# A change to a kernel

A Trainium2 kernel in raw Bass. Each change is traced through the code before it is run; then its result is given, and at the end why.

## The kernel

This version passes the check below. Parts that the changes do not touch are left out, as marked.

~~~python
from contextlib import ExitStack
import concourse.bass as bass
from concourse import mybir
P = 128
D = 256
DC = D // P
EPS = 1e-5
F32 = mybir.dt.float32
F32R = mybir.dt.float32r
BF16 = mybir.dt.bfloat16
U32 = mybir.dt.uint32
ALU = mybir.AluOpType
# ... lines 13 to 23 left out
    def sb(self, name, shape, dt=F32):
        return self.ctx.enter_context(self.nc.sbuf_tensor(f"{self.stage}_{name}", shape, dt))
    def ps(self, name, shape, dt=F32):
        return self.ctx.enter_context(self.nc.psum_tensor(f"{self.stage}_{name}", shape, dt))
    def sem(self, name):
        self.sems.append(self.nc.alloc_semaphore(name=f"{self.stage}_{name}"))
        return self.sems[-1]
BLOCK = 512
BLOCKS = 23
CONSTANTS = ("ident", "cols", "iota")
def stats_buffers(s, T):
    return dict(
        raw=s.sb("ln_raw", [P, T, 6]), tmp=s.sb("ln_tmp", [P, 4, T]), mean=s.sb("ln_mean", [P, T]),
        var=s.sb("ln_var", [P, T]), std=s.sb("ln_std", [P, T]), rstd=s.sb("ln_rstd", [P, T]),
        raw_done=s.sem("ln_raw_done"), step=s.sem("ln_step"), var_done=s.sem("ln_var_done"),
        std_done=s.sem("ln_std_done"), rstd_done=s.sem("ln_rstd_done"))
def dve_stats(dve, x, T, ln, arrived=None):
    if arrived:
        share = T // len(arrived)
        for t in range(T):
            if t % share == 0:
                dve.wait_ge(arrived[t // share], 16)
            dve.bn_stats(ln["raw"][:, t, :], x[:, t, :]).then_inc(ln["raw_done"], 1)
    else:
        unroll = 8
        with dve.Fori(0, T // unroll) as i:
            for k in range(unroll):
                dve.bn_stats(ln["raw"][:, i * unroll + k, :], x[:, i * unroll + k, :]).then_inc(ln["raw_done"], 1)
    raw, tmp, step = ln["raw"], ln["tmp"], ln["step"]
    mean_sum, mean_diff, dev_sum, diff_sq = (tmp[:, k, :] for k in range(4))
    dve.wait_ge(ln["raw_done"], T)
    dve.tensor_tensor(mean_sum, raw[:, :, 1], raw[:, :, 4], ALU.add).then_inc(step, 1)
# ... lines 56 to 58 left out
    dve.tensor_scalar(ln["mean"][:, :], mean_sum, 0.5, None, ALU.mult).then_inc(step, 1)
    dve.scalar_tensor_tensor(out=diff_sq, in0=mean_diff, scalar=0.25, in1=mean_diff,
                             op0=ALU.mult, op1=ALU.mult).then_inc(step, 1)
    dve.wait_ge(step, 5)
    dve.scalar_tensor_tensor(out=ln["var"][:, :], in0=dev_sum, scalar=1.0 / D, in1=diff_sq,
                             op0=ALU.mult, op1=ALU.add).then_inc(ln["var_done"], 1)
    dve.wait_ge(ln["std_done"], 1)
    dve.reciprocal(ln["rstd"][:, :], ln["std"][:, :]).then_inc(ln["rstd_done"], 1)
    dve.wait_ge(ln["rstd_done"], 1)
def act_std(act, ln, eps_col):
    act.wait_ge(ln["var_done"], 1)
    act.activation(ln["std"][:, :], ln["var"][:, :], ACT.Sqrt, bias=eps_col).then_inc(ln["std_done"], 1)
def dve_normalise(dve, out, x, ln, t):
    return dve.tensor_scalar(out, x[:, t, :], ln["mean"][:, bass.ds(t, 1)], ln["rstd"][:, bass.ds(t, 1)],
                             ALU.subtract, ALU.mult)
def load_x(sp, core, x_dram, x_in, const_dram, const_in):
    T = core["T"]
# ... lines 76 to 82 left out
def stage_route(nc, core, stage, x1, x2, xn, route, router, weights, load=None):
    T, x = core["T"], core["x"]
    RING = 4
    G = T // RING
    E = router["E"]
    with ExitStack() as ctx:
        s = Scope(nc, ctx, stage)
        ln = stats_buffers(s, T)
        tr = [s.ps(f"tr{k}", [P, DC, P]) for k in range(RING)]
        xn_ready, tr_done = s.sem("xn_ready"), s.sem("tr_done")
# ... lines 93 to 107 left out
        before = s.sb("before", [P, P])
# ... lines 109 to 111 left out
        slot = s.sb("slot", [P, 2, T])
# ... lines 113 to 161 left out
        def _(dve):
            dve_stats(dve, x, T, ln, x_in)
            if load:
                dve.wait_ge(const_in, 16 * len(CONSTANTS))
            for t in range(RING):
                dve_normalise(dve, xn[:, t, :], x, ln, t).then_inc(xn_ready, 1)
# ... lines 168 to 171 left out
            for t in range(T):
# ... lines 173 to 175 left out
                if t + RING < T:
                    dve_normalise(dve, xn[:, t + RING, :], x, ln, t + RING).then_inc(xn_ready, 1)
# ... lines 178 to 201 left out
            dve.tensor_scalar(route["share"][:, 0, :], half[:, :], 0.5, None, ALU.mult).then_inc(wstep, 1)
            dve.wait_ge(wstep, 4)
            dve.tensor_tensor(route["share"][:, 1, :], ex[:, :], route["share"][:, 0, :], ALU.mult).then_inc(wstep, 1)
# ... lines 205 to 207 left out
            n, shift = 1, 1
            while shift < T:
                a, b = run[(n - 1) % 2], run[n % 2]
                dve.wait_ge(sstep, n)
                dve.tensor_tensor(b[:, T:2 * T, :], a[:, T:2 * T, :], a[:, T - shift:2 * T - shift, :], ALU.add).then_inc(sstep, 1)
                n, shift = n + 1, shift * 2
# ... lines 214 to 216 left out
            dve.tensor_scalar(fills[:, :], iota[:, 0:E], float(BLOCK), None, ALU.mult).then_inc(sstep, 1)
# ... lines 218 to 225 left out
            for k, shift in enumerate((1, 2, 4)):
                a, b = ends[k % 2], ends[(k + 1) % 2]
                dve.wait_ge(sstep, n)
                dve.tensor_tensor(b[:, E:2 * E], a[:, E:2 * E], a[:, E - shift:2 * E - shift], ALU.add).then_inc(sstep, 1)
                n += 1
            dve.wait_ge(sstep, n)
            dve.tensor_scalar(base[:, :], ends[1][:, E - 1:2 * E - 1], float(BLOCK), None, ALU.mult).then_inc(sstep, 1)
# ... lines 233 to 239 left out
            for k in range(2):
                dve.tensor_tensor(pick[:, k, :, :], pick[:, k, :, :], at_slot[:, :, :], ALU.mult).then_inc(sstep, 1)
# ... lines 242 to 247 left out
            dve.tensor_copy(route["slot"][:, :, :], slot[:, :, :]).then_inc(sstep, 1)
        @block.scalar
        def _(act):
            if load:
                act.wait_ge(const_in, 16 * len(CONSTANTS))
            act_std(act, ln, core["cols"][:, 0:1])
# ... lines 254 to 257 left out
            for t in range(T):
                act.wait_ge(tr_done, t + 1)
# ... lines 260 to 266 left out
        def _(pe):
            def transposes(t):
                pe.wait_ge(xn_ready, t + 1)
                for c in range(DC):
                    mm = pe.transpose(tr[t % RING][:, c, :], xn[:, t, c * P:(c + 1) * P], core["ident"][:, :])
                mm.then_inc(tr_done, 1)
# ... lines 273 to 306 left out
def stage_experts(nc, core, stage, x1, x2, xn, route, first_up, first_dn, up_dram, dn_dram, NE, gather):
    T, x = core["T"], core["x"]
    F = up_dram.shape[2] // DC
    FT = F // P
    TT = BLOCK // P
    G = T // TT
    N = BLOCK
    slots_x, slots_y = route["slots_x"], route["slots_y"]
    with ExitStack() as ctx:
        s = Scope(nc, ctx, stage)
        (raw_up, _, up1, up2), (raw_dn, _, dn1, dn2) = first_up, first_dn
        h = s.sb("h", [P, FT, N])
        h1, h2 = s.sb("h1", [P, FT, N], F32R), s.sb("h2", [P, FT, N], F32R)
# ... lines 320 to 322 left out
        y_out = [xn[:, k * TT:(k + 1) * TT, :] for k in range(2)]
        RING = 8
        y_in = [xn[:, 2 * TT + 2 * k:2 * TT + 2 * k + 2, :] for k in range(RING)]
        hp = [s.ps(f"hp{f}", [P, N]) for f in range(FT)]
# ... lines 327 to 330 left out
        y_got = [s.sem(f"y_got{k}") for k in range(RING)]
        up1_done, up_split, dn1_done, dn_split = (s.sem(n) for n in ("up1_done", "up_split", "dn1_done", "dn_split"))
        hp_ready, act_done, h_split, yp_ready = (s.sem(n) for n in ("hp_ready", "act_done", "h_split", "yp_ready"))
        y_taken, tr_done, xb1_done, xb2_done = (s.sem(n) for n in ("y_taken", "tr_done", "xb1_done", "xb2_done"))
        half_added, added = s.sem("half_added"), s.sem("added")
        block = ctx.enter_context(nc.Block())
        @block.sync
        def _(sp):
            sp.wait_ge(scattered, 16 * 2 * T)
            def store(j):
                sp.wait_ge(y_taken, (G + j) * 2 + 2)
                out = slots_y[j * N:(j + 1) * N, :].rearrange("(t p) d -> p t d", p=P)
                sp.dma_start(out, y_out[j % 2]).then_inc(stored[j % 2], 16)
            for j in range(BLOCKS):
                e = sp.value_load(route["expert"][0:1, j:j + 1], min_val=0, max_val=NE - 2)
                if j >= 2:
                    sp.wait_ge(tr_done, j - 1)
# ... lines 348 to 351 left out
                sp.dma_start(raw_up[:, :], up_dram[bass.ds(e, 1), :, :].rearrange("e p n -> (e p) n")).then_inc(up_in, 16)
# ... lines 353 to 356 left out
                sp.dma_start(raw_dn[:, :], dn_dram[bass.ds(e, 1), :, :].rearrange("e p n -> (e p) n")).then_inc(dn_in, 16)
            store(BLOCKS - 2)
            store(BLOCKS - 1)
            if not gather:
# ... lines 361 to 363 left out
        def _(pool):
            for t in range(T):
                for k in range(2):
                    at = bass.IndirectOffsetOnAxis(ap=route["slot"][:, k, t:t + 1], axis=0)
                    pool.indirect_dma_start(slots_x[:, :], at, xn[:, t, :], None).then_inc(scattered, 16)
            for j in range(BLOCKS):
                n = G + j
                pool.wait_ge(up_in, 16 * (j + 1))
                pool.wait_ge(hp_ready, n * FT)
# ... lines 373 to 380 left out
            if gather:
                for k in range(2):
                    pool.wait_ge(stored[k], 16 * ((BLOCKS + 1 - k) // 2))
            for t in range(T if gather else 0):
                if t >= RING:
                    pool.wait_ge(added, t - RING + 1)
                for k in range(2):
                    at = bass.IndirectOffsetOnAxis(ap=route["slot"][:, k, t:t + 1], axis=0)
                    pool.indirect_dma_start(y_in[t % RING][:, k, :], None, slots_y[:, :], at).then_inc(y_got[t % RING], 16)
        @block.tensor
        def _(pe):
            def ups(n, parts, first):
                for f in range(FT):
                    if not first:
                        pe.wait_ge(act_done, n * FT + f + 1 - FT)
# ... lines 396 to 402 left out
            def down(t, f):
                for k, (a, b) in enumerate(((h1, dn1), (h1, dn2), (h2, dn1))):
                    mm = pe.matmul(yp[t // 2][:, t % 2, :], a[:, f, t * P:(t + 1) * P], b[:, f * D:(f + 1) * D],
                                   start=(f == 0 and k == 0), stop=(f == FT - 1 and k == 2))
                return mm
            def downs(n, first):
                for f in range(FT - 1):
                    pe.wait_ge(h_split, n * FT + f + 1)
# ... lines 411 to 414 left out
                pe.wait_ge(h_split, n * FT + FT)
                for u in range(2):
                    down(2 * u, FT - 1)
                for u in range(2):
                    for f in range(FT):
                        mm = down(2 * u + 1, f)
                    mm.then_inc(yp_ready, 1)
            def transposes(j, k):
# ... lines 423 to 428 left out
                mm.then_inc(tr_done, 1)
# ... lines 430 to 446 left out
        def _(act):
            def silus(n, first):
                for f in range(FT):
                    act.wait_ge(hp_ready, n * FT + f + 1)
                    if not first:
                        act.wait_ge(h_split, n * FT + f + 1 - FT)
                    act.activation(h[:, f, :], hp[f][:, :], ACT.Silu)
                    act.activation(h1[:, f, :], hp[f][:, :], ACT.Silu).then_inc(act_done, 1)
            def turned_out(j, k):
                act.wait_ge(tr_done, j + 1)
# ... lines 457 to 472 left out
        def _(dve):
            def splits(n):
                for f in range(FT):
                    dve.wait_ge(act_done, n * FT + f + 1)
# ... lines 477 to 482 left out
            for g in range(G):
                splits(g)
                for u in range(2):
                    dve.wait_ge(yp_ready, g * 2 + u + 1)
                    for i in range(2):
                        tile = x[:, g * TT + 2 * u + i, :]
                        mm = dve.scalar_tensor_tensor(out=tile, in0=yp[u][:, i, :], scalar=0.5, in1=tile,
                                                      op0=ALU.mult, op1=ALU.add)
# ... lines 491 to 496 left out
            for t in range(T if gather else 0):
                y = y_in[t % RING]
                dve.wait_ge(y_got[t % RING], 32 * (t // RING + 1))
                dve.scalar_tensor_tensor(out=y[:, 0, :], in0=y[:, 0, :], scalar=route["share"][:, 0, t:t + 1], in1=x[:, t, :],
                                         op0=ALU.mult, op1=ALU.add).then_inc(half_added, 1)
                dve.wait_ge(half_added, t + 1)
                dve.scalar_tensor_tensor(out=x[:, t, :], in0=y[:, 1, :], scalar=route["share"][:, 1, t:t + 1], in1=y[:, 0, :],
                                         op0=ALU.mult, op1=ALU.add).then_inc(added, 1)
def stage_spikes(nc, core, stage, x1, x2, fc, pj, out_dram=None, late=None):
    T, x = core["T"], core["x"]
    STEPS, BETA, THRESHOLD = 5, 0.9, 1.0
    F = fc[0].shape[1] // DC
    FT = F // P
    HT, UT = 4, 3
    TT = 4
    N = TT * P
    groups = [(t, TT) for t in range(0, T - TT, TT)] + [(T - TT, TT // 2), (T - TT // 2, TT // 2)]
    G = len(groups)
    L = 2 + 3 * (STEPS - 1)
    Y_READ = L - 3
    RING = 8
    EARLY = (3, 4, 6, 7)
# ... lines 519 to 530 stand in the diff
        h1, h2 = s.sb("h1", [P, HT, N], F32R), s.sb("h2", [P, HT, N], F32R)
        y, mem, leak, spk = (s.sb(n, [P, TT, D]) for n in ("y", "mem", "leak", "spk"))
        hp = [s.ps(f"hp{f}", [P, N]) for f in range(UT)]
        trp = s.ps("trp", [P, N])
        yp = [s.ps(f"yp{k}", [P, TT, D]) for k in range(2)]
        weights_in = [s.sem(f"weights_in{n}") for n in range(4)]
        cast_done, split_done = s.sem("cast_done"), s.sem("split_done")
        xn_ready, tr_done, x1_done, x2_done = (s.sem(n) for n in ("xn_ready", "tr_done", "x1_done", "x2_done"))
        hp_ready, relu_done, act_done, h_split = (s.sem(n) for n in ("hp_ready", "relu_done", "act_done", "h_split"))
        h_used, y_ready, neuron, stored = s.sem("h_used"), s.sem("y_ready"), s.sem("neuron"), s.sem("stored")
        block = ctx.enter_context(nc.Block())
        halves = []
        for half in range(2):
            for (w_raw, src, first, second), c in ((fc, DC), (pj, 1)):
                halves.append(tuple(w.rearrange("p (c n) -> p c n", c=c)[:, :, half * (DC * F // c // 2):(half + 1) * (DC * F // c // 2)]
                                    for w in (w_raw[:, :], src, first[:, :], second[:, :])))
        def turned(t):
            return [trp, *hp][t][:, 0:DC * P] if t < TT else trp[:, 0:DC * P]
        def columns(t):
            return slice(t % (2 * TT) * P, (t % (2 * TT) + 1) * P)
        def next_tile(g, f):
            k = f - (2 if g == 0 else 1)
            return groups[g + 1][0] + k if g + 1 < G and 0 <= k < groups[g + 1][1] else None
        @block.sync
        def _(sp):
            for n, (w_raw, src, _, _) in enumerate(halves):
                sp.dma_start(w_raw, src).then_inc(weights_in[n], 16)
            if out_dram is not None:
                ov = out_dram.rearrange("(t p) d -> p t d", p=P)
                for g, (at, tiles) in enumerate(groups):
# ... lines 561 to 564 left out
        def _(pe):
            def transposes(t):
                pe.wait_ge(xn_ready, t + 1)
                if t >= TT:
                    pe.wait_ge(x2_done, t)
                for c in range(DC):
                    mm = pe.transpose(turned(t)[:, c * P:(c + 1) * P], xn[:, t % TT, c * P:(c + 1) * P], core["ident"][:, :])
                mm.then_inc(tr_done, 1)
            def up(g, f):
                n = g * FT + f
                tile, tiles = groups[g]
# ... lines 576 to 591 left out
            def down(g, f):
                n = g * FT + f
# ... lines 594 to 598 left out
                for t in range(groups[g][1]):
                    for k, (a, b) in enumerate(((h1, pj[2]), (h1, pj[3]), (h2, pj[2]))):
                        mm = pe.matmul(yp[g % 2][:, t, :], a[:, f % HT, t * P:(t + 1) * P], b[:, f * D:(f + 1) * D],
                                       start=(f == 0 and k == 0 and t % 2 == 0), stop=(f == FT - 1 and k == 2),
# ... lines 603 to 605 left out
                transposes(t)
            up(0, 0)
            up(0, 1)
            for g in range(G):
                for f in range(FT):
                    if f == 0:
                        up(g, 2)
                        up(g, 3)
                    elif 2 <= f < FT - 2:
                        up(g, f + 2)
                    elif f >= FT - 2 and g + 1 < G:
                        up(g + 1, f - FT + 2)
                    if next_tile(g, f) is not None:
                        transposes(next_tile(g, f))
                    down(g, f)
        @block.scalar
        def _(act):
            def cast(n):
                act.wait_ge(weights_in[n], 16)
                w_raw, _, first, _ = halves[n]
                act.activation(first, w_raw, ACT.Copy).then_inc(cast_done, 1)
# ... lines 627 to 632 stand in the diff
                act.wait_ge(hp_ready, n + 1)
                if n >= 2:
                    act.wait_ge(act_done, n - 1)
                act.activation(r[:, n % 2, 0:cols], hp[n % UT][:, 0:cols], ACT.Relu).then_inc(relu_done, 1)
                act.wait_ge(relu_done, n + 1)
                if n >= HT:
                    act.wait_ge(h_split, n + 1 - HT)
                act.activation(h[:, n % HT, 0:cols], r[:, n % 2, 0:cols], ACT.Square)
                if n >= HT:
                    act.wait_ge(h_used, n + 1 - HT)
                act.activation(h1[:, n % HT, 0:cols], r[:, n % 2, 0:cols], ACT.Square).then_inc(act_done, 1)
            def copy_y(g):
                act.wait_ge(h_used, (g + 1) * FT)
                if g:
                    act.wait_ge(neuron, (g - 1) * L + 3)
                tiles = groups[g][1]
# ... lines 649 to 658 stand in the diff
                for f in range(FT):
                    if f == 0:
                        if g:
                            copy_y(g - 1)
                        squares(g, 2)
                        squares(g, 3)
                    elif 2 <= f < FT - 2:
                        squares(g, f + 2)
                    elif f >= FT - 2 and g + 1 < G:
# ... lines 668 to 691 stand in the diff
                if n >= HT:
                    pool.wait_ge(h_used, n + 1 - HT)
                cols = groups[g][1] * P
                pool.tensor_tensor(h2[:, n % HT, 0:cols], h[:, n % HT, 0:cols], h1[:, n % HT, 0:cols].bitcast(F32),
# ... lines 696 to 715 stand in the diff
                if late:
                    share, y_row = late[2], y_in[t % RING]
                    dve.wait_ge(y_got[t % RING], 32 * (t // RING + 1))
                    dve.scalar_tensor_tensor(out=y_row[:, 0, :], in0=y_row[:, 0, :], scalar=share[:, 0, t:t + 1], in1=x[:, t, :],
                                             op0=ALU.mult, op1=ALU.add).then_inc(half_added, 1)
                    dve.wait_ge(half_added, t + 1)
                    dve.scalar_tensor_tensor(out=x[:, t, :], in0=y_row[:, 1, :], scalar=share[:, 1, t:t + 1], in1=y_row[:, 0, :],
                                             op0=ALU.mult, op1=ALU.add).then_inc(added, 1)
                    dve.wait_ge(added, t + 1)
                dve.bn_stats(raw[:, t, :], x[:, t, :]).then_inc(raw_done, 1)
            def part_var(q):
                at = slice(q * TT, (q + 1) * TT)
                mean_sum, mean_diff, dev_sum, diff_sq = (tmp[:, n, at] for n in range(4))
                dve.wait_ge(raw_done, (q + 1) * TT)
                dve.tensor_tensor(mean_sum, raw[:, at, 1], raw[:, at, 4], ALU.add).then_inc(ln_step, 1)
# ... lines 731 to 737 stand in the diff
                dve.wait_ge(ln_step, 6 * q + 6)
                dve.tensor_tensor(var[:, at], dev_sum, diff_sq, ALU.add).then_inc(var_done, 1)
            def split(n):
                dve.wait_ge(cast_done, n + 1)
                w_raw, _, first, second = halves[n]
                dve.tensor_tensor(second, w_raw, first.bitcast(F32), ALU.subtract).then_inc(split_done, 1)
            def rest(t):
                dve.wait_ge(x1_done, t + 1)
# ... lines 746 to 755 stand in the diff
                dve.wait_ge(y_ready, g + 1)
                return dve.tensor_scalar(rows(spk, g), rows(y, g), THRESHOLD, None, ALU.is_gt)
            def decay(k):
                return lambda g: dve.scalar_tensor_tensor(out=rows(leak, g), in0=rows(mem if k > 1 else y, g), scalar=BETA,
                                                          in1=rows(yp[g % 2], g), op0=ALU.mult, op1=ALU.add)
            def reset(k):
                return lambda g: dve.scalar_tensor_tensor(out=rows(mem, g), in0=rows(mem if k > 1 else y, g),
                                                          scalar=THRESHOLD, in1=rows(leak, g), op0=ALU.is_gt,
                                                          op1=ALU.subtract, reverse1=True)
            def count(k):
                return lambda g: dve.scalar_tensor_tensor(out=rows(spk, g), in0=rows(mem, g), scalar=THRESHOLD,
                                                          in1=rows(spk, g), op0=ALU.is_gt, op1=ALU.add)
            def add_to_x(g):
                at, tiles = groups[g]
                xg = x[:, at:at + tiles, :]
                return dve.scalar_tensor_tensor(out=xg, in0=rows(spk, g), scalar=0.5 / STEPS, in1=xg,
                                                op0=ALU.mult, op1=ALU.add)
            chain = [first]
            for k in range(1, STEPS):
                chain += [decay(k), reset(k), count(k)]
            chain.append(add_to_x)
            def neuron_step(g, k):
                if g * L + k:
                    dve.wait_ge(neuron, g * L + k)
                chain[k](g).then_inc(neuron, 1)
            def neuron_steps(g, lo, hi):
                for k in range(lo, hi):
                    neuron_step(g, k)
            def part(q):
                for t in range(q * TT, (q + 1) * TT):
# ... lines 786 to 808 stand in the diff
                for k in range(TT):
                    neuron_steps(g - 1, done, EARLY[k])
# ... lines 811 to 817 stand in the diff
                    part_var(g + 3)
                neuron_steps(g - 1, done, L)
            neuron_steps(G - 1, 0, L)
def wait_if(eng, sem, value):
    if not isinstance(value, int) or value > 0:
        eng.wait_ge(sem, value)
def stage_linear_attention(nc, core, stage, ins, slots_y, slot, share):
    T, x = core["T"], core["x"]
    H, DV, DF = 8, 32, 64
    NP = H // 2
    SCALE = DF ** -0.5
    with ExitStack() as ctx:
        s = Scope(nc, ctx, stage)
        RING, PART, AHEAD = 8, 4, 6
        y_in = [s.sb(f"y_in{k}", [P, 2, D]) for k in range(RING)]
        raw, tmp = s.sb("ln_raw", [P, T, 6]), s.sb("ln_tmp", [P, 4, T])
        ln = dict(mean=s.sb("ln_mean", [P, T]), rstd=s.sb("ln_rstd", [P, T]))
        var = s.sb("ln_var", [P, T])
        y_got = [s.sem(f"y_got{k}") for k in range(RING)]
        half_added, added, raw_done, ln_step, var_done, rstd_done = (s.sem(n) for n in (
            "half_added", "added", "raw_done", "ln_step", "var_done", "rstd_done"))
# ... lines 839 to 845 left out
        xn, xT = s.sb("xn", [P, 2, D]), s.sb("xT", [P, 2, DC, P])
# ... lines 847 to 852 left out
        half_neg = s.sb("half_neg", [P, H])
# ... lines 854 to 861 left out
        w_in, fm_in, zeroed, prep, half_set = (s.sem(n) for n in ("w_in", "fm_in", "zeroed", "prep", "half_set"))
        wf_ready, wf_done = s.sem("wf_ready"), s.sem("wf_done")
        names = ("xn_ready", "tr_done", "xT_done", "q_ready", "k_ready", "v_ready", "q_done", "k_done", "v_done",
# ... lines 865 to 889 left out
        def _(pool):
            pool.memset(half_neg[:, :], -0.5).then_inc(half_set, 1)
            pool.wait_ge(half_set, 1)
            def gather(t):
                if t >= RING:
                    pool.wait_ge(added, t - RING + 1)
                for k in range(2):
                    at = bass.IndirectOffsetOnAxis(ap=slot[:, k, t:t + 1], axis=0)
                    pool.indirect_dma_start(y_in[t % RING][:, k, :], None, slots_y[:, :], at).then_inc(y_got[t % RING], 16)
            def part_rstd(q):
                at = slice(q * PART, (q + 1) * PART)
                pool.wait_ge(var_done, q + 1)
                pool.tensor_tensor(ln["rstd"][:, at], var[:, at], half_neg[:, 0:PART], ALU.pow).then_inc(rstd_done, 1)
            for t in range(RING):
                gather(t)
            part_rstd(0)
            for t in range(T):
                if t + RING < T:
                    gather(t + RING)
                pool.wait_ge(m["ms_done"], t + 1)
                wait_if(pool, m["on_done"], t - 1)
                pool.tensor_tensor(rs[:, t % 2, :], ms[:, t % 2, :], half_neg[:, :], ALU.pow).then_inc(m["rs_done"], 1)
# ... lines 912 to 914 left out
        def _(pe):
# ... lines 916 to 924 left out
            def x_transposes(t, k):
                pe.wait_ge(m["xn_ready"], t + 1)
                wait_if(pe, m["v_done"], t)
                for c in range(DC):
                    mm = pe.transpose(trp[:, c, :], xn[:, k, c * P:(c + 1) * P], core["ident"][:, :])
                mm.then_inc(m["tr_done"], 1)
# ... lines 931 to 1011 left out
        def _(act):
            for n, src in enumerate((qp, kp)):
# ... lines 1014 to 1016 left out
                act.activation(w_feat[n][:, :, :, 1, :], src[:, :, :].rearrange("p (c j) (h e) -> p c (j h) e", c=DC, e=32),
                               ACT.Copy, scale=-1.0).then_inc(wf_done, 1)
            act.wait_ge(prep, 3)
            def front(t, k):
                act.wait_ge(m["tr_done"], t + 1)
# ... lines 1022 to 1025 left out
                act.activation(qf[:, k, :, :], qp[:, :, :], ACT.Exp, bias=b_col[0][:, 0:1]).then_inc(m["q_done"], 1)
                act.wait_ge(m["k_ready"], t + 1)
                act.activation(kf[:, k, :, :], kp[:, :, :], ACT.Exp, bias=b_col[1][:, 0:1]).then_inc(m["k_done"], 1)
# ... lines 1029 to 1031 left out
            def o_out(t, k):
                act.wait_ge(m["o_ready"], t + 1)
                wait_if(act, m["on_done"], t - 1)
                act.activation(o[:, k, :], op[:, :], ACT.Copy, scale=SCALE).then_inc(m["o_done"], 1)
                act.activation(sq[:, k, :], op[:, :], ACT.Square, scale=SCALE).then_inc(m["sq_done"], 1)
# ... lines 1037 to 1046 left out
        def _(dve):
# ... lines 1048 to 1051 left out
            def add_rows(t):
                y = y_in[t % RING]
                dve.wait_ge(y_got[t % RING], 32 * (t // RING + 1))
                dve.scalar_tensor_tensor(out=y[:, 0, :], in0=y[:, 0, :], scalar=share[:, 0, t:t + 1], in1=x[:, t, :],
                                         op0=ALU.mult, op1=ALU.add).then_inc(half_added, 1)
                dve.wait_ge(half_added, t + 1)
                dve.scalar_tensor_tensor(out=x[:, t, :], in0=y[:, 1, :], scalar=share[:, 1, t:t + 1], in1=y[:, 0, :],
                                         op0=ALU.mult, op1=ALU.add).then_inc(added, 1)
                dve.wait_ge(added, t + 1)
                dve.bn_stats(raw[:, t, :], x[:, t, :]).then_inc(raw_done, 1)
                if t % PART == PART - 1:
                    part_var(t // PART)
            def part_var(q):
                at = slice(q * PART, (q + 1) * PART)
                mean_sum, mean_diff, dev_sum, diff_sq = (tmp[:, n, at] for n in range(4))
                dve.wait_ge(raw_done, (q + 1) * PART)
                dve.tensor_tensor(mean_sum, raw[:, at, 1], raw[:, at, 4], ALU.add).then_inc(ln_step, 1)
                dve.tensor_tensor(mean_diff, raw[:, at, 1], raw[:, at, 4], ALU.subtract).then_inc(ln_step, 1)
                dve.tensor_tensor(dev_sum, raw[:, at, 2], raw[:, at, 5], ALU.add).then_inc(ln_step, 1)
                dve.wait_ge(ln_step, 6 * q + 3)
                dve.tensor_scalar(ln["mean"][:, at], mean_sum, 0.5, None, ALU.mult).then_inc(ln_step, 1)
                dve.scalar_tensor_tensor(out=diff_sq, in0=mean_diff, scalar=0.25, in1=mean_diff,
                                         op0=ALU.mult, op1=ALU.mult).then_inc(ln_step, 1)
                dve.tensor_scalar(dev_sum, dev_sum, 1.0 / D, EPS, ALU.mult, ALU.add).then_inc(ln_step, 1)
                dve.wait_ge(ln_step, 6 * q + 6)
                dve.tensor_tensor(var[:, at], dev_sum, diff_sq, ALU.add).then_inc(var_done, 1)
            def normalise(t):
                dve.wait_ge(rstd_done, t // PART + 1)
                dve_normalise(dve, xn[:, t % 2, :], x, ln, t).then_inc(m["xn_ready"], 1)
            for t in range(AHEAD):
                add_rows(t)
                if t == PART - 1:
                    for k in range(2):
                        normalise(k)
            dve.wait_ge(w_in, 16 * 8)
            for n in range(2):
                dve.tensor_tensor(b_col[n][:, :], b_raw[n][:, :], core["cols"][:, 1:2], ALU.mult).then_inc(prep, 1)
            dve.tensor_scalar(wo[:, :, :], wo_raw[:, :, :], rms[:, 0:1], None, ALU.mult).then_inc(prep, 1)
# ... lines 1090 to 1094 left out
            def mask(t, k):
                wait_if(dve, m["o_ready"], t - 1)
                for half in range(2):
                    dve.wait_ge(m["a_ready"], t * 2 + half + 1)
                    dve.tensor_tensor(am[:, k, 4 * half:4 * half + 4, :], ap[half][:, :, :],
                                      keep[:, :].unsqueeze(1).broadcast_to([P, 4, P]), ALU.mult).then_inc(m["masked"], 1)
# ... lines 1101 to 1113 left out
            def norm_a(t, k):
# ... lines 1115 to 1117 left out
                dve.tensor_scalar(ms[:, k, :], ss[:, k, :], 1.0 / DV, EPS, ALU.mult, ALU.add).then_inc(m["ms_done"], 1)
            def norm_b(t, k):
                dve.wait_ge(m["rs_done"], t + 1)
                dve.tensor_tensor(on[:, k, :].rearrange("p (h e) -> p h e", e=DV),
                                  o[:, k, :].rearrange("p (h e) -> p h e", e=DV),
                                  rs[:, k, :].unsqueeze(2).broadcast_to([P, H, DV]), ALU.mult).then_inc(m["on_done"], 1)
            v_out(0, 0)
            def step(t, k, has_next, has_two):
                first = isinstance(t, int) and t == 0
                mask(t, k)
                if has_two:
                    normalise(t + 2)
# ... lines 1130 to 1144 left out
def stage_softmax_attention(nc, core, stage, ins):
    T = core["T"]
    Tok = T * P
    H, HD = 16, 16
# ... lines 1149 to 1158 left out
def softmax_project(nc, core, stage, ins, qk_parts, v, H, HD):
    T, x = core["T"], core["x"]
    TT = 4
    G = T // TT
    N = TT * P
    with ExitStack() as ctx:
        s = Scope(nc, ctx, stage)
        ln = stats_buffers(s, T)
        w = s.sb("w", [P, DC, 3 * D])
        xn, xT = s.sb("xn", [P, 2, D]), s.sb("xT", [P, 2, DC, N])
# ... lines 1169 to 1174 left out
        names = ("xn_ready", "tr_done", "xT_done", "q_ready", "part1", "part2", "v_ready", "v_done")
# ... lines 1176 to 1178 left out
        def groups(eng, step):
# ... lines 1180 to 1185 left out
        def _(sp):
            sp.dma_start(w[:, :, :], ins["swqvk"].rearrange("p (c n) -> p c n", c=DC)).then_inc(w_in, 16)
            with sp.Fori(0, G) as g:
                for j in range(4):
                    sp.wait_ge(m["part2"], g * 4 + (j + 1))
                    dst = qk_parts[j // 2, :, (j % 2) * P:(j % 2 + 1) * P, bass.ts(g, N)]
# ... lines 1192 to 1195 left out
        def _(pe):
            pe.wait_ge(w_in, 16)
            def transposes(t, k):
                pe.wait_ge(m["xn_ready"], t + 1)
                wait_if(pe, m["xT_done"], t - 1)
                for c in range(DC):
                    mm = pe.transpose(trp[k][:, c, :], xn[:, k, c * P:(c + 1) * P], core["ident"][:, :])
                mm.then_inc(m["tr_done"], 1)
# ... lines 1204 to 1223 left out
            groups(pe, step)
        @block.scalar
        def _(act):
            act_std(act, ln, core["cols"][:, 0:1])
            def xT_out(t, k, gk, j):
                act.wait_ge(m["tr_done"], t + 1)
# ... lines 1230 to 1242 left out
            groups(act, step)
        @block.vector
        def _(dve):
            dve_stats(dve, x, T, ln)
            def normalise(t, k):
                wait_if(dve, m["tr_done"], t - 1)
                dve_normalise(dve, xn[:, k, :], x, ln, t).then_inc(m["xn_ready"], 1)
            for t in range(TT):
                normalise(t, t % 2)
            def step(g, k, position):
                if position != "last":
                    normalise(g * TT + TT, 0)
                for j in range(4):
# ... lines 1256 to 1259 left out
                    if position != "last" and j < TT - 1:
                        normalise(g * TT + (TT + j + 1), (j + 1) % 2)
# ... lines 1262 to 1265 left out
            groups(dve, step)
def heads_plan(G, TG, LAG, LEAD):
    steps = [(g, kt) for g in range(G) for kt in range(TG * (g + 1))]
    NS, N = len(steps), TG * P
# ... lines 1270 to 1286 left out
        at, done, n = [[] for _ in steps], 0, 0
# ... lines 1288 to 1326 left out
def softmax_heads(nc, core, stage, ins, qk_parts, v, o_all, H, HD):
    T = core["T"]
# ... lines 1329 to 1332 left out
    N = TG * P
    M = HD + 1
    KA, KS = 3 * HD, 3 * HD + 2
    SCALE = float(D) ** -0.5
    P_RING, ST_RING, A_RING, LAG = 4, 3, 2, 2
    HN = N // 2
    steps, first, at, ends = heads_plan(G, TG, LAG, 10 * TG)
# ... lines 1340 to 1376 left out
    with ExitStack() as ctx:
# ... lines 1378 to 1416 left out
        def _(sp):
            for n, name in enumerate(("hide_qk2", "ident2")):
                sp.dma_start(mask_raw[:, n, :, :], ins[name]).then_inc(mask_in, 16)
            def load(pair, k, piece):
                cols = slice(piece * N, (piece + 1) * N)
                for h in range(2):
                    rows = bass.ds((pair * 2 + h) * HD, HD)
                    b = 64 * h
                    for n, part in enumerate((0, 0, 1)):
                        sp.dma_start(qs[k][b + n * HD:b + (n + 1) * HD, cols].bitcast(F32), qk_parts[0, part, rows, cols]).then_inc(qk_in[k], 16)
# ... lines 1427 to 1453 left out
        def _(pool):
# ... lines 1455 to 1464 left out
            def take_v(pair, k):
                if not (isinstance(pair, int) and pair < 2):
                    pool.wait_ge(m["pv_done"], pair * NS - NS)
                pool.tensor_tensor(vh[k][:, :, :, 0:HD], v[:, :, bass.ds(pair * 2, 2), :],
# ... lines 1469 to 1479 left out
            def normalise(pair, g, place):
                n = pair * G + g
                k = g % 2
                pool.wait_ge(m["a_free"], place + 1 + A_RING)
                pool.wait_ge(m["rden_done"], n + 1)
                pool.tensor_tensor(o_all[:, g * TG:(g + 1) * TG, bass.ds(pair * 2, 2), :], og[k][:, :, :, 0:HD],
                                   rden[k][:, :, :, :].broadcast_to([P, TG, 2, HD]), ALU.mult).then_inc(m["norm_done"], 1)
# ... lines 1487 to 1498 left out
            def body(pair, k, half, has_prev, has_next):
                for i, items in enumerate(at):
# ... lines 1501 to 1503 left out
                    for item in here(items, has_prev, has_next):
# ... lines 1505 to 1507 left out
                        if kind == "out":
                            normalise(pair + rel, a, ring_base(pair) + places[has_prev, has_next][item])
# ... lines 1510 to 1512 left out
            normalise(PAIRS - 1, G - 1, LAST)
        @block.tensor
        def _(pe):
# ... lines 1516 to 1540 left out
            def gather(pair, g, place, slot, count):
                pe.wait_ge(m["a_free"], place + 1)
                pe.wait_ge(m["op_out"], pair * G + g + 1)
                for j in range(2):
                    mm = pe.transpose(ap[slot][:, 0, j * P:(j + 1) * P], op_sb[g % 2][:, j * P:(j + 1) * P], core["ident"][:, :])
                mm.then_inc(m["a_ready"], count)
            def item_of(pair, k, item, place, slot):
# ... lines 1548 to 1552 left out
                else:
                    gather(pair + rel, a, place, slot, 1 + (PAD if item == DONE else 0))
# ... lines 1555 to 1619 left out
            gather(PAIRS - 1, G - 1, LAST, LAST % A_RING, 1)
        @block.scalar
        def _(act):
# ... lines 1623 to 1627 left out
            def exps(pair, k, i):
# ... lines 1629 to 1632 left out
                for h in range(2):
                    if h:
                        act.wait_ge(m["s_ready"], pair * (2 * NS) + 2 * i + 2)
                    act.activation(p[i % P_RING][:, h, lo:N], st[(2 * i + h) % ST_RING][:, lo:N], ACT.Exp,
                                   scale=SCALE).then_inc(m["exp_done"], 1)
# ... lines 1638 to 1706 left out
def softmax_output(nc, core, stage, ins, o_all, H, HD):
    T, x = core["T"], core["x"]
    with ExitStack() as ctx:
# ... lines 1710 to 1715 left out
        m = {n: s.sem(n) for n in ("tr_done", "oT_done", "y_ready", "x_done")}
# ... lines 1717 to 1721 left out
        def _(pe):
            def transposes(t):
# ... lines 1724 to 1727 left out
                mm.then_inc(m["tr_done"], 1)
# ... lines 1729 to 1740 left out
        def _(act):
            for t in range(T):
                act.wait_ge(m["tr_done"], t + 1)
# ... lines 1744 to 1751 left out
def build(nc, ins, out_dram):
    Tok = ins["x"].shape[0]
    T = Tok // P
    with ExitStack() as ctx:
        s = Scope(nc, ctx, "core")
        NE = ins["up"].shape[0]
        core = dict(T=T, x=s.sb("x", [P, T, D]), ident=s.sb("ident", [P, P]), cols=s.sb("cols", [P, 4]),
                    iota=s.sb("iota", [P, 32]))
        slot, share = s.sb("slot", [P, 2, T], U32), s.sb("share", [P, 2, T])
        slots_x, slots_y = (nc.dram_tensor(n, (BLOCKS * BLOCK, D), F32, kind="Internal").ap() for n in ("slots_x", "slots_y"))
        for n, kind in enumerate(STAGES):
            if kind in ("moe", "spike"):
                with ExitStack() as parts:
# ... lines 1765 to 1772 left out
                    if kind == "moe":
                        xn = sp.sb("xn", [P, T, D])
                        route = dict(slot=slot, share=share,
                                     expert=sp.sb("expert", [P, BLOCKS], U32), slots_x=slots_x, slots_y=slots_y)
                        router = dict(E=NE - 1, w=ins["rw"], b=ins["rb"], before=ins["before"])
                        stage_route(nc, core, f"route{n}", x1, x2, xn, route, router, weights, (ins["x"], ins) if n == 0 else None)
                        stage_experts(nc, core, f"experts{n}", x1, x2, xn, route, *weights, ins["up"], ins["dn"], NE,
                                      gather=False)
                    else:
                        stage_spikes(nc, core, f"spikes{n}", x1, x2, *weights,
                                     out_dram=out_dram if n == len(STAGES) - 1 else None,
                                     late=(slots_y, slot, share) if STAGES[n - 1] == "moe" else None)
            if kind == "lin":
                stage_linear_attention(nc, core, f"lin{n}", ins, slots_y, slot, share)
# ... lines 1787 to 1846 left out
~~~

## The check

Each version is built for the chip and then run in the instruction-level simulator with its race detector on. The run must end, and the outputs must be finite and agree with the reference within bounds. A version can fail by a data race, a semaphore race, a deadlock, NaN or inf, wrong values, a read of memory that it has not written, or a refusal by the build. The simulator fills memory that was never written with NaN and refuses most reads of bytes that still belong to an earlier tile.

## Change 1, to the kernel above

~~~diff
--- before.py
+++ after.py
@@ -519,12 +519,12 @@
     with ExitStack() as ctx:
         s = Scope(nc, ctx, stage)
         raw, tmp, var = s.sb("ln_raw", [P, T, 6]), s.sb("ln_tmp", [P, 4, T]), s.sb("ln_var", [P, T])
-        ln = dict(mean=s.sb("ln_mean", [P, T]), rstd=s.sb("ln_rstd", [P, T]))
+        less_mean, rstd, shift = (s.sb(n, [P, T]) for n in ("ln_less_mean", "ln_rstd", "ln_shift"))
         half_neg = s.sb("half_neg", [P, TT])
         y_in = [s.sb(f"y_in{k}", [P, 2, D]) for k in range(RING)] if late else None
         y_got = [s.sem(f"y_got{k}") for k in range(RING)]
-        half_added, added, raw_done, ln_step, var_done, rstd_done, half_set = (s.sem(n) for n in (
-            "half_added", "added", "raw_done", "ln_step", "var_done", "rstd_done", "half_set"))
+        half_added, added, raw_done, ln_step, var_done, rstd_done, shift_done, half_set = (s.sem(n) for n in (
+            "half_added", "added", "raw_done", "ln_step", "var_done", "rstd_done", "shift_done", "half_set"))
         xn = s.sb("xn", [P, TT, D])
         r = s.sb("r", [P, 2, N])
         h = s.sb("h", [P, HT, N])
@@ -627,6 +627,13 @@
             def turned_out(t):
                 act.wait_ge(tr_done, t + 1)
                 act.activation(x1[:, :, columns(t)], turned(t).rearrange("p (c n) -> p c n", c=DC), ACT.Copy).then_inc(x1_done, 1)
+            def normalise(t):
+                if t < T:
+                    act.wait_ge(shift_done, t // TT + 1)
+                    if t >= TT:
+                        act.wait_ge(tr_done, t - TT + 1)
+                    act.activation(xn[:, t % TT, :], x[:, t, :], ACT.Identity, bias=shift[:, t:t + 1],
+                                   scale=rstd[:, t:t + 1]).then_inc(xn_ready, 1)
             def squares(g, f):
                 n = g * FT + f
                 cols = groups[g][1] * P
@@ -649,10 +656,14 @@
                 act.activation(y[:, 0:tiles, :], yp[g % 2][:, 0:tiles, :], ACT.Copy).then_inc(y_ready, 1)
             cast(0)
             for t in range(TT):
+                normalise(t)
+            for t in range(TT):
                 turned_out(t)
             cast(1)
             squares(0, 0)
             squares(0, 1)
+            for t in range(TT, 2 * TT):
+                normalise(t)
             cast(2)
             cast(3)
             for g in range(G):
@@ -668,24 +679,26 @@
                         squares(g + 1, f - FT + 2)
                     if next_tile(g, f) is not None:
                         turned_out(next_tile(g, f))
+                        normalise(next_tile(g, f) + TT)
             copy_y(G - 1)
         @block.gpsimd
         def _(pool):
             pool.memset(half_neg[:, :], -0.5).then_inc(half_set, 1)
             pool.wait_ge(half_set, 1)
-            def gather(t):
+            def gather(t, k):
                 if late and t < T:
                     slots_y, slot, _ = late
-                    if t >= RING:
+                    if k == 0 and t >= RING:
                         pool.wait_ge(added, t - RING + 1)
-                    for k in range(2):
-                        at = bass.IndirectOffsetOnAxis(ap=slot[:, k, t:t + 1], axis=0)
-                        pool.indirect_dma_start(y_in[t % RING][:, k, :], None, slots_y[:, :], at).then_inc(y_got[t % RING], 16)
+                    at = bass.IndirectOffsetOnAxis(ap=slot[:, k, t:t + 1], axis=0)
+                    pool.indirect_dma_start(y_in[t % RING][:, k, :], None, slots_y[:, :], at).then_inc(y_got[t % RING], 16)
             def part_rstd(q):
                 if q * TT < T:
                     at = slice(q * TT, (q + 1) * TT)
                     pool.wait_ge(var_done, q + 1)
-                    pool.tensor_tensor(ln["rstd"][:, at], var[:, at], half_neg[:, :], ALU.pow).then_inc(rstd_done, 1)
+                    pool.tensor_tensor(rstd[:, at], var[:, at], half_neg[:, :], ALU.pow).then_inc(rstd_done, 1)
+                    pool.wait_ge(rstd_done, q + 1)
+                    pool.tensor_tensor(shift[:, at], less_mean[:, at], rstd[:, at], ALU.mult).then_inc(shift_done, 1)
             def rest(g, f):
                 n = g * FT + f
                 pool.wait_ge(act_done, n + 1)
@@ -696,20 +709,21 @@
                                    ALU.subtract).then_inc(h_split, 1)
             for q in range(2):
                 for t in range(q * TT, (q + 1) * TT):
-                    gather(t)
+                    for k in range(2):
+                        gather(t, k)
                 part_rstd(q)
             for g in range(G):
                 for f in range(FT):
                     rest(g, f)
                     if g == 0:
-                        gather(2 * TT + f)
-                        if f == FT - 2:
+                        for k in range(2):
+                            gather(2 * TT + f, k)
+                        if f == FT - 1:
                             part_rstd(2)
                     else:
-                        if f == (2 if g == 1 else 0):
+                        gather((g + 3) * TT + f // 2, f % 2)
+                        if f == (4 if g == 1 else 1):
                             part_rstd(g + 2)
-                        if f % 2 == 0:
-                            gather((g + 3) * TT + f // 2)
         @block.vector
         def _(dve):
             def arrive(t):
@@ -731,7 +745,7 @@
                 dve.tensor_tensor(mean_diff, raw[:, at, 1], raw[:, at, 4], ALU.subtract).then_inc(ln_step, 1)
                 dve.tensor_tensor(dev_sum, raw[:, at, 2], raw[:, at, 5], ALU.add).then_inc(ln_step, 1)
                 dve.wait_ge(ln_step, 6 * q + 3)
-                dve.tensor_scalar(ln["mean"][:, at], mean_sum, 0.5, None, ALU.mult).then_inc(ln_step, 1)
+                dve.tensor_scalar(less_mean[:, at], mean_sum, -0.5, None, ALU.mult).then_inc(ln_step, 1)
                 dve.scalar_tensor_tensor(out=diff_sq, in0=mean_diff, scalar=0.25, in1=mean_diff,
                                          op0=ALU.mult, op1=ALU.mult).then_inc(ln_step, 1)
                 dve.tensor_scalar(dev_sum, dev_sum, 1.0 / D, EPS, ALU.mult, ALU.add).then_inc(ln_step, 1)
@@ -746,10 +760,6 @@
                 at = columns(t)
                 dve.tensor_tensor(x2[:, :, at], turned(t).rearrange("p (c n) -> p c n", c=DC), x1[:, :, at].bitcast(F32),
                                   ALU.subtract).then_inc(x2_done, 1)
-            def normalise(t):
-                if t < T:
-                    dve.wait_ge(rstd_done, t // TT + 1)
-                    dve_normalise(dve, xn[:, t % TT, :], x, ln, t).then_inc(xn_ready, 1)
             def rows(tile, g):
                 return tile[:, 0:groups[g][1], :]
             def first(g):
@@ -786,23 +796,16 @@
                     arrive(t)
                 part_var(q)
             part(0)
-            for t in range(TT):
-                normalise(t)
             split(0)
             for t in range(TT):
                 rest(t)
             split(1)
             part(1)
-            for t in range(TT, 2 * TT):
-                normalise(t)
             split(2)
             split(3)
             for k in range(TT):
-                arrive(2 * TT + k)
                 rest(TT + k)
-            part_var(2)
-            for k in range(TT):
-                normalise(2 * TT + k)
+            part(2)
             part(3)
             for g in range(1, G):
                 done = 0
@@ -811,7 +814,6 @@
                     done = EARLY[k]
                     if g + 1 < G and k < groups[g + 1][1]:
                         rest(groups[g + 1][0] + k)
-                        normalise(groups[g + 1][0] + k + TT)
                     if (g + 3) * TT < T:
                         arrive((g + 3) * TT + k)
                 if (g + 3) * TT < T:
~~~

### Trace

1. The diff, hunk by hunk.
 - Buffers: `ln` (mean, rstd) becomes `less_mean, rstd, shift`, each [P, T]. One semaphore is new, `shift_done`.
 - ACT helper: `normalise(t)` is new. It reads `x`, `shift` and `rstd`, writes `xn[:, t % TT]`, and increments `xn_ready`.
 - ACT prologue: `normalise(0..3)` goes after `cast(0)`, and `normalise(4..7)` after `squares(0, 1)`.
 - ACT loop: `normalise(next_tile(g, f) + TT)` follows each `turned_out`. On Pool, `gather` takes `k`, and `part_rstd` adds a product into `shift`.
 - Pool loop: `part_rstd(2)` moves from `f == FT - 2` to `f == FT - 1`. Later parts move to f = 4 for g = 1 and f = 1 after that. For g >= 1 gathers go one half per f.
 - DVE `part_var`: it writes `less_mean` with factor -0.5.
 - DVE: its `normalise` is removed, with its `rstd_done` wait. The prologue uses `part(2)`, and the loop loses its normalise call.

2. Space and operands. The two stat tiles become three, so one [P, 32] fp32 tile is added, 128 bytes per partition, and the growth is small. The ACT instruction takes [P, 1] pointer operands for bias and scale, which the Trainium skill's ScalarE page allows, and it computes func(scale * in + bias). With scale = rstd and bias = -mean * rstd the result is (x - mean) * rstd. The factor -0.5 on `mean_sum` gives -mean, so the sign is right. Pool's product has all its operands in SBUF.

3. Is `shift` written before it is read? DVE writes `less_mean` with an increment of `ln_step`, then does `dve.wait_ge(ln_step, 6 * q + 6)` before `var`, which increments `var_done`. Pool does `pool.wait_ge(var_done, q + 1)`, writes `rstd`, waits `rstd_done >= q + 1`, and writes `shift` with `shift_done`. ACT waits `shift_done >= t // TT + 1`. For t = 0 that is 1, for t = 7 it is 2. Both operands are covered, and `x` is covered too, because `raw_done` comes after `added` on the same chain.

4. Can ACT overwrite `xn` while PE still reads it? For t >= 4 there is `act.wait_ge(tr_done, t - TT + 1)`. For t = 4 it waits for 1, the transposes of tile 0, which sit in the same slot. For t = 8 it waits for 5, the transposes of tile 4. Closed. `add_to_x(g)` writes `x` only after `y_ready` of group g, which lies behind the transposes that needed `xn_ready` from the reads of `x`.

5. Sizes. Top-2 routing with E experts needs at most 2 * T * P / 512 + E - 1 blocks. With 23 blocks, E = 8 and T = 32 would fit, though those shapes are not printed. FT can be bounded from printed code. `next_tile(0, f)` uses k = f - 2 and must reach k = 3 for tile 7 to be turned, so FT >= 6. Pool's passing gathers, `gather(2 * TT + f)` for tiles 8 to 15 followed by group 1 starting at tile 16, need FT = 8. FT = 8 is used below.

6. Prologue progress. Pool gathers tiles 0..3, then does `part_rstd(0)`, gathers 4..7, and does `part_rstd(1)`. DVE runs `part(0)`, `split(0)`, `rest(0..3)`, `split(1)`, `part(1)`. ACT's `normalise(0..3)` needs shift_done 1, which rests on `part(0)`. `split(0)` rests on `cast(0)`, issued before it. `normalise(4..7)` needs shift_done 2, from `part(1)`, and that part waits for nothing ACT issues later. The prologue ends with shift_done = 2.

7. ACT in g = 0. `squares(0, 0)` and `squares(0, 1)` are done. At f = 0 come `squares(0, 2)` and `squares(0, 3)`; act_done can reach 4. At f = 1, `2 <= f` is false and `next_tile(0, 1)` has k = -1, so nothing is issued. At f = 2, `squares(g, f + 2)` is `squares(0, 4)`, so act_done reaches 5. Then `next_tile(0, 2)` is groups[1][0] + 0 = 4, so `turned_out(4)` and `normalise(8)` follow. The latter is `act.wait_ge(shift_done, t // TT + 1)` = 3.

8. Who raises shift_done to 3? Only `part_rstd(2)`. Its new place is `if f == FT - 1:` in g = 0, which is f = 7, after `rest(0, 7)` and the gathers of tile 15.

9. Can Pool reach f = 7 while ACT stands at `normalise(8)`? `rest(g, f)` begins with `n = g * FT + f` and `pool.wait_ge(act_done, n + 1)`. `rest(0, 4)` needs act_done 5 and passes. `rest(0, 5)` needs act_done 6, which is the increment of `squares(0, 5)`. ACT issues that one at f = 3, behind the wait of step 7. `squares(0, 7)`, needed by `rest(0, 7)`, stands at f = 5.
 The cycle is: ACT waits for shift_done 3. Pool must first pass `rest(0, 5)`, `rest(0, 6)` and `rest(0, 7)`. These need act_done 6, 7 and 8 from ACT instructions behind its own wait.

10. Does the cycle depend on FT = 8? With FT = 6, `squares(0, 5)` still comes at f = 3, and `part_rstd(2)` sits at f = 5 behind `rest(0, 5)`, which needs act_done 6. The same block occurs. The guard `if t < T` does not skip t = 8, since `groups` has a second group and the passing prologue handled tiles up to 11. The old place f = FT - 2 held no such cycle, because the waiter was DVE: `rest(TT + k)` for all four k came before `normalise(2 * TT + k)`, and ACT never waited for rstd there, so it could run its squares ahead.

11. Does a late gather matter instead? Tiles 8 to 11 are gathered at f = 0..3, before the block, so DVE's `part(2)` can complete and var_done reaches 3. Only Pool's place in its own program keeps the third part from being computed. In the later groups, g = 1 has `part_rstd(3)` at f = 4 behind `rest(1, 4)`, which needs act_done 13. ACT at g = 1, f = 1 wants `normalise(12)`, which is shift_done 4, with squares only through (1, 3) issued, so act_done is 12. That place would block as well.

12. Other places. `gather(t, 0)` carries the `added` wait and `gather(t, 1)` follows it on the same queue, so both are guarded, and `y_got` still counts 32 per tile. No race was found before the block. The fault is certain on every schedule, because it rests on program order on two engines and on counted increments. The new ScalarE wait for shift_done 3 meets a Pool program that can raise it only after three later ScalarE results. The forecast is a hang in the first group of the spike stage, with ACT at `normalise(8)` and Pool at `rest(0, 5)`.

Verdict before the run: it deadlocks (chance of passing: 2 in 100).

### Result

The version deadlocked.

~~~text
DeadlockException: Deadlock detected!
simulate(): machine quiescent with 21 timeline(s) still parked — deadlock:
  core 0 I-13286: parked on SemWait { wait: SyncWait { sync_type: semaphore, id: 125, ant_name: Some("spikes3_x2_done"), wait_mode: sem_ge_imm, wait_value: Some(6), wait_reg: None }, receive_overhead_ns: 29 }
  core 0 I-14718: parked on SemWait { wait: SyncWait { sync_type: semaphore, id: 114, ant_name: Some("spikes3_shift_done"), wait_mode: sem_ge_imm, wait_value: Some(3), wait_reg: None }, receive_overhead_ns: 4 }
  core 0 I-15512: parked on SemWait { wait: SyncWait { sync_type: semaphore, id: 128, ant_name: Some("spikes3_act_done"), wait_mode: sem_ge_imm, wait_value: Some(6), wait_reg: None }, receive_overhead_ns: 8 }
  core 0 I-15958: parked on SemWait { wait: SyncWait { sync_type: semaphore, id: 124, ant_name: Some("spikes3_x1_done"), wait_mode: sem_ge_imm, wait_value: Some(6), wait_reg: None }, receive_overhead_ns: 7 }
[cut]
~~~

## Trying a fix

Steps 7 to 9 explain `shift_done` 3 and `act_done` 6: ScalarE stands at `normalise(8)`, Pool at `rest(0, 5)`. The message, cut after four waits, shows a second cycle. `x1_done` 6 is VectorE in `rest(5)`; `turned_out(5)` stands behind `normalise(8)`. So `part(2)`, placed after `rest(4..7)`, never raises `var_done` to 3, against step 11. `x2_done` 6 is TensorE in `transposes(6)`, behind `rest(5)`. A repair needs both `part(2)` before those rests and `part_rstd(2)` no later than f = 4; f = TT - 1 follows the gather of tile 11. In group 1, `normalise(12)` needs `shift_done` 4 while squares end at (1, 3), or `act_done` 12, so `part_rstd(3)` goes to f = 2. Later groups' f = 1 needs only squares issued one group earlier.

~~~diff
--- before.py
+++ after.py
@@ -719,9 +719,9 @@
                         for k in range(2):
                             gather(2 * TT + f, k)
-                        if f == FT - 1:
+                        if f == TT - 1:
                             part_rstd(2)
                     else:
                         gather((g + 3) * TT + f // 2, f % 2)
-                        if f == (4 if g == 1 else 1):
+                        if f == (2 if g == 1 else 1):
                             part_rstd(g + 2)
         @block.vector
@@ -804,7 +804,7 @@
             split(2)
             split(3)
+            part(2)
             for k in range(TT):
                 rest(TT + k)
-            part(2)
             part(3)
             for g in range(1, G):
~~~

`part(2)` now needs only gathers through tile 11, which Pool issues after `rest(0, 3)` and `act_done` 4. Pool then raises `shift_done` to 3 before `normalise(8)` needs it, and to 4 after `rest(1, 2)`. TensorE waits longer for `rest(4)`, but nothing in `part(2)` needs that work. The remaining risks are left-out waits and the different rounding of scale plus shift ahead of the spike thresholds, which the hang hid. The order argument weighs more. Chance of passing: 83 in 100.

The patched version passed the check.

The pass confirms that the three moves together remove the hang and keep the values within bounds; no run tested a hunk alone, and the patched version was not run on a chip. "A repair needs both" holds only while ScalarE's calls stay put: issuing `normalise(8)` to `normalise(11)` after `turned_out(7)` and `squares(0, 7)` is another place for the first group. Even with those calls in place, "before those rests" is stricter than needed: `part(2)` must precede `rest(5)`, but may follow `rest(4)`, because `turned_out(4)` is issued before `normalise(8)`. Nor does the order show that Pool raises `shift_done` to 3 "before `normalise(8)` needs it": ScalarE may arrive first and wait, and the wait ends because nothing the count needs stands behind it. The patch cures the fault but puts `rest(4)` to `rest(7)` behind all of `part(2)`. The old interleaving of `arrive(2 * TT + k)` with `rest(TT + k)` had already been removed by change 1.

## Why change 1 failed

The rule comes from the code: a queue cannot pass its own wait, so no increment that is needed to reach the awaited count may depend on an instruction behind that wait. Both branches of the chain to `shift_done` must keep it, the one through Pool's `act_done` waits and the one through VectorE's `x1_done` waits.

Before the change the wait for `rstd_done` stood on VectorE, after `rest(TT + k)` for all four k. ScalarE had no such wait and could issue its squares and `turned_out` calls ahead, which fed both branches. Moving the wait to ScalarE put those calls behind it, while VectorE's `part(2)` still followed the rests.

A chip would hang too: the waits are semaphore waits in the program, and the Trainium skill's page on debugging hangs lists an unsatisfiable set of waits as a cause. This was not run on a chip.

The trace in hindsight. The forecast was right. Steps 7 to 9 decided it.

Step 11 is false in "so DVE's `part(2)` can complete and var_done reaches 3": VectorE reaches `part(2)` only after `rest(5)` to `rest(7)`. Its "Only Pool's place in its own program" fails likewise; an earlier `part_rstd(2)` alone would still hang.

Step 12 undercounts in "only after three later ScalarE results": six are needed, `squares(0, 5)` to `squares(0, 7)` for Pool and `turned_out(5)` to `turned_out(7)` for VectorE.

Step 11's second stall, at `normalise(12)`, follows from the printed order. The patched version removes it by computing `part_rstd(3)` at f = 2; no run showed that stall alone.

To carry over. When a step moves from one engine's queue to another's, list everything the new wait needs through every engine on the chain, and check that none of it depends on an instruction the new host issues later. After finding one cycle, finish the other branches of the chain before saying that one place alone blocks.
